# A change to a kernel

A Trainium2 kernel in raw Bass. Each change is traced through the code before it is run; then its result is given, and at the end why.

## The inputs

From the reference program:

~~~python
kernel_name = 'mk_gnn_preln_d4_gnn_r32_5a5eee'
~~~

The reference program's inputs, by name, type and shape:

~~~text
x: float32 [50000, 128]
src: int32 [50000]
dst: int32 [50000]
edge_weight: float32 [50000]
L0_gnn_W1: float32 [128, 128]
L0_gnn_b1: float32 [128]
L0_gnn_W2: float32 [128, 128]
L0_gnn_b2: float32 [128]
L1_gnn_W: float32 [128, 256]
L1_gnn_b: float32 [128]
L2_gnn_W_self1: float32 [128, 256]
L2_gnn_W_neigh1: float32 [128, 256]
L2_gnn_b1: float32 [256]
L2_gnn_W_self2: float32 [256, 128]
L2_gnn_W_neigh2: float32 [256, 128]
L2_gnn_b2: float32 [128]
L3_gnn_We1: float32 [257, 128]
L3_gnn_be1: float32 [128]
L3_gnn_We2: float32 [128, 128]
L3_gnn_be2: float32 [128]
L3_gnn_Wu1: float32 [256, 128]
L3_gnn_bu1: float32 [128]
L3_gnn_Wu2: float32 [128, 128]
L3_gnn_bu2: float32 [128]
L3_gnn_gamma: float32 [128]
L3_gnn_beta: float32 [128]
~~~

## The kernel

This version passes the check below. Parts that the changes do not touch are left out, as marked.

~~~python
from contextlib import ExitStack
import concourse.bass as bass
from concourse import mybir
F32 = mybir.dt.float32
F16 = mybir.dt.float16
I32 = mybir.dt.int32
ALU = mybir.AluOpType
ACT = mybir.ActivationFunctionType
ds = bass.ds
P = 128
NODES = 50000
EDGES = 50000
BLOCKS = 392
TILES = 392
NP = BLOCKS * P
PAD_NODE = NP - 1
FULL = NODES // P
REST = NODES - FULL * P
# ... lines 19 to 22 left out
CH = 4
# ... lines 24 to 26 left out
Q4 = 4
BC = BLOCKS // Q4
GROUPS = BLOCKS // Q4
TURNS = GROUPS // 2
RING = 32
GC = 4
AGR = 52
W4 = Q4 * P
# ... lines 35 to 37 left out
class Chain:
    def __init__(self, eng, sem):
        self.eng, self.sem, self.done, self.i, self.k, self.per = eng, sem, 0, None, 0, 0
# ... lines 41 to 46 left out
    def mark(self, ins):
        ins.then_inc(self.sem, 1)
        if self.i is None:
            self.done += 1
            return self.done
        self.k += 1
        return self.i, self.per, self.done - self.first * self.per + self.k
# ... lines 54 to 57 left out
    def after(self, mark):
        if not isinstance(mark, int):
            mark = mark[0] * mark[1] + mark[2]
        self.eng.wait_ge(self.sem, mark)
    def link(self, ins):
        self.after(self.mark(ins))
def staggered(eng, parts, chain=None, links=0):
    most = max(lag for lag, _ in parts)
    first = max(1, (most + 3) // 2)
    first += (TURNS - first) % 2
    for n in range(2 * first):
        for lag, do in parts:
            if n >= lag:
                do(*divmod(n - lag, 2))
    with eng.Fori(first, TURNS - 1, 2) as i:
        if chain:
            chain.turn(i, 2 * links, first)
        for b in range(4):
            for lag, do in parts:
                back, parity = divmod(b - lag, 2)
                do(i + back, parity)
        if chain:
            chain.over(TURNS)
    for n in range(GROUPS, GROUPS + most):
        for lag, do in parts:
            if n - lag < GROUPS:
                do(*divmod(n - lag, 2))
def program(nc, a, out):
    with ExitStack() as ctx, ExitStack() as early:
        def sb(name, shape, dt=F32):
            return ctx.enter_context(nc.sbuf_tensor(name, shape, dt))
        def tmp(name, shape, dt=F32):
            return early.enter_context(nc.sbuf_tensor(name, shape, dt))
        def sem(name):
            return ctx.enter_context(nc.semaphore(name))
        def pair(name):
            return [sem(f"{name}{k}") for k in range(2)]
# ... lines 95 to 108 left out
        def q(t):
            return t.rearrange("p (j d) -> p j d", j=Q4)
# ... lines 111 to 123 left out
        w1 = sb("w1", [P, P]); w2 = sb("w2", [P, P]); wlT = sb("wlT", [P, 2, P])
        w31 = sb("w31", [P, 2, 2 * P])
        ws1, wn1 = w31[:, 0, :], w31[:, 1, :]
        w42 = sb("w42", [P, 2, 2, P])
        we1 = sb("we1", [P, 2, P])
        wu1 = sb("wu1", [P, 2, P]); wu2 = sb("wu2", [P, P])
        b1col = sb("b1col", [P, 2]); bu1col = sb("bu1col", [P, 1])
        b1bc = sb("b1bc", [P, P]); we1c = sb("we1c", [P, P])
# ... lines 132 to 138 stand in the diff
        iota_i = tmp("iota_i", [P, STEPS], I32); iota_h = tmp("iota_h", [P, BLOCKS], F16)
        upper = tmp("upper", [P, P]); upper_h = tmp("upper_h", [P, P], F16)
        lower_h = tmp("lower_h", [P, P], F16); ones_h = tmp("ones_h", [P, P], F16)
        part_i = tmp("part_i", [P, 1], I32); part_f = tmp("part_f", [P, 1])
        cut_i = tmp("cut_i", [P, TILES], I32)
# ... lines 144 to 152 stand in the diff
        cnt = tmp("cnt", [BC, Q4]); cntk = tmp("cntk", [BC, Q4]); big = tmp("big", [BC, 1])
        pair_in = tmp("pair_in", [BC, Q4, 2]); rho = tmp("rho", [BC, Q4]); before = tmp("before", [BC, Q4])
        before_i = tmp("before_i", [BC, Q4], I32); first = tmp("first", [BC, Q4]); start = tmp("start", [BC, Q4])
        diag = tmp("diag", [BC, Q4, BC]); blk = tmp("blk", [BC, Q4])
        tri = tmp("tri", [BC, BLOCKS]); prec = tmp("prec", [BC, Q4, BLOCKS]); perm = tmp("perm", [BC, Q4, BLOCKS])
# ... lines 158 to 169 left out
        pack = [tmp(f"pack{k}", [P, CH, 4], I32) for k in range(2)]
        e_in = tmp("e_in", [BC, Q4, P * 4], I32); e_f = tmp("e_f", [BC, P]); e_dst = tmp("e_dst", [BC, Q4, P])
        sel = tmp("sel", [BC, 2, STEPS])
        wl = tmp("wl", [P, 2 * P]); we2 = tmp("we2", [P, P]); we2T = tmp("we2T", [P, P]); be2col = tmp("be2col", [P, 1])
# ... lines 174 to 180 stand in the diff
        H = sb("H", [P, 2, 2, W4])
        ES = sb("ES", [P, 2, W4])
        RB = [w42[0:1, :, :, :].rearrange("p h k d -> p (h k d)"), w31[0:1, :, :].rearrange("p h d -> p (h d)")]
        banks = ctx.enter_context(nc.psum_tensor("banks", [P, 8 * W4], F32))
# ... lines 185 to 193 stand in the diff
        s_dg = sem("degree_rank_order"); s_dgt = sem("degree_rows"); s_dgc = sem("degree_rows_read"); s_dr = sem("degree_rows_stored")
        s_tabm = sem("table_products"); s_tabr = sem("table_reads"); s_ge = sem("table_masks")
        s_diag = sem("diag_made"); s_base = sem("rank_bases"); s_rk = sem("rank_onehots")
        s_rank = sem("rank_products"); s_rr = sem("rank_reads"); s_pack = pair("rows_packed")
        s_scat = pair("rows_placed"); s_el = sem("sorted_loaded"); s_ec = sem("sorted_cast")
        s_et = sem("sorted_turned"); s_er = sem("sorted_read"); s_sel = sem("tile_masks"); s_selm = sem("tile_products")
        s_rel = sem("walk_ready"); s_wt = sem("weights_turned"); s_ezero = sem("message_tail_zeroed"); s_tq = sem("message_steps_stored"); s_steps = sem("message_steps_loaded")
        tiles_ready = sem("tiles_ready"); win_done = sem("windows_done"); oh_ready = sem("onehots_ready")
        ev_act = sem("sums_copied"); ev_first = sem("first_sums_copied")
        chunk_in = [sem(f"chunk_gathered{k}") for k in range(RING // GC)]
        idx_own = sem("indices_copied")
        paced = sem("paced")
        link_v = sem("vector_link")
        s_var = sem("variances_made"); s_sd = sem("deviations_made"); s_pre = sem("rows_prepared"); s_ho = sem("rows_normed"); s_tr = sem("rows_turned"); s_ht = sem("turned_copied")
        s_mm = sem("products_made"); s_t1 = sem("table_copied"); s_t2 = sem("state_added")
        s_mma = sem("hidden_products"); s_hid = sem("hidden_made"); s_fin = sem("output_made")
        s_row = sem("rows_scaled")
        s_es = sem("edges_summed"); s_gl = sem("messages_made")
# ... lines 212 to 221 stand in the diff
        def turns(d, w, i=0):
            return i * TURN[w][min(d, 6)] + TURNS * sum(TURN[w][:d])
        def need(eng, s, value):
            if not isinstance(value, int) or value > 0:
                eng.wait_ge(s, value)
        def settled(eng, d):
            for what, sems in (("st", st), ("sv", sv), ("sh", sh)):
                for k in range(2):
                    need(eng, sems[k], turns(d + 1, what))
        why = "counts of edges and blocks bound every entry"
        def entries(eng, table, n, most):
            return [nc.s_assert_within(v, 0, most, skip_runtime_bounds_check_because=why) for v in
                    nc.values_load_multi_w_load_instructions(table, engines=[eng.engine], min_val=0, max_val=most,
                                                             skip_runtime_bounds_check_because=why)[1]]
# ... lines 236 to 241 stand in the diff
        def half_of(d, b, k):
            if d == 4:
                return [ps[7 - 3 * h].rearrange("p (j k d) -> p j k d", j=2, k=2)[:, :, k, :] for h in range(2)]
            return [banks[:, 5 * W4:7 * W4].rearrange("p (j k d) -> p j k d", j=Q4, k=2)[:, :, k, :]]
# ... lines 246 to 248 left out
        def stand(eng):
            eng.sem_inc(paced, 1)
        @block.sync
        def _(sp):
# ... lines 253 to 255 left out
            for t, name in ((src_o, "src"), (dst_o, "dst"), (ew_o, "edge_weight")):
                sp.dma_start(t[0:whole, :], a[name][0:whole * full].rearrange("(p c) -> p c", c=full)).then_inc(s_load, 16)
                sp.dma_start(t[whole:whole + 1, 0:EDGES - whole * full],
                             a[name][whole * full:EDGES].rearrange("(p c) -> p c", p=1)).then_inc(s_load, 16)
# ... lines 260 to 279 left out
            for dst_, src_ in loads:
                sp.dma_start(dst_, src_, allow_slow_non_contiguous=True).then_inc(s_w, 16)
            sp.wait_ge(s_const, 3)
            sp.dma_start(e_d[TILES * P:(TILES + US) * P].rearrange("(t p) d -> p t d", p=P),
# ... lines 284 to 312 stand in the diff
                g = 2 * i + b
                for j, r in enumerate(spots(g)):
                    if isinstance(g, int) and g == GROUPS - 1 and j >= 2:
                        part = slice((j - 2) * (REST // 2), (j - 1) * (REST // 2))
                        sp.dma_start(q(x_rank[g])[part, 2, :], rest(2)[part]).then_inc(sx[b], 16)
                        continue
                    r = nc.s_assert_within(r, 0, (FULL - 1) * P, skip_runtime_bounds_check_because="the last two ranks are the last two blocks")
                    sp.dma_start(q(x_rank[g])[:, j, :], a["x"][ds(r, P), :]).then_inc(sx[b], 16)
            staggered(sp, [(1, store0), (1, by_rank)])
            for k in range(2):
                sp.wait_ge(s_scat[k], 16 * TILES // 2)
# ... lines 324 to 328 left out
            sp.sem_inc(s_tq, 1)
            def placed(d, table, buf, ready, done):
                def do(i, b):
                    g = 2 * i + b
                    sp.wait_ge(ready[0], g + (at(d, ready[1]) + 1))
                    stand(sp)
                    for j, r in enumerate(spots(g)):
                        sp.dma_start(table[ds(r, P), :], q(buf[:, b, :])[:, j, :]).then_inc(done[b], 16)
                return do
            def whole_rows(d, table, buf, ready, done):
                def do(i, b):
                    g = 2 * i + b
                    sp.wait_ge(ready[0], g + (at(d, ready[1]) + 1))
                    stand(sp)
                    sp.dma_start(table[g], Z4(i, b) if buf is H else buf[:, b, :]).then_inc(done[b], 16)
                return do
            def loaded(d, table, buf, free, done):
                def do(i, b):
                    g = 2 * i + b
                    need(sp, free[0], g + (at(d, free[1]) - 1))
                    stand(sp)
                    sp.dma_start(buf[:, b, :] if len(buf.shape) == 3 else buf[:, b, 0, :], table[g]).then_inc(done[b], 16)
                return do
            def kept(d, what, sems):
                for k in range(2):
                    sp.wait_ge(sems[k], turns(d + 1, what))
            staggered(sp, [(0, placed(1, tabs[1], T1, (s_t1, "t1"), st))])
            for k in range(2):
                sp.wait_ge(sx[k], 64 * TURNS)
            def load2(i, b):
# ... lines 359 to 361 left out
                sp.dma_start(XB[:, b, 0:2 * P], x_rank[g][:, 0:2 * P]).then_inc(in_[b], 16)
                if isinstance(g, int) and g == GROUPS - 1:
                    sp.dma_start(q(XB[:, b, :])[0:REST, 2, :], rest(2)).then_inc(in_[b], 16)
                    return
                sp.dma_start(XB[:, b, 2 * P:4 * P], x_rank[g][:, 2 * P:4 * P]).then_inc(in_[b], 16)
# ... lines 367 to 370 left out
            def placed5(i, b):
# ... lines 372 to 376 left out
                for j, r in enumerate(spots(g)):
                    sp.dma_start(pairs.rearrange("(n k) d -> n k d", k=2)[ds(r, P), :, :], T12[:, b, :, j * P:(j + 1) * P]).then_inc(st[b], 16)
# ... lines 379 to 396 left out
            def load_edges(i, b):
                w = 2 * i + b
                for k in range(2):
                    if isinstance(w, int):
                        sp.wait_ge(est[k], 16 * min((w + 5 - k) // 2, TURNS))
# ... lines 402 to 407 left out
                sp.dma_start(M[:, (2 + b) * US:(3 + b) * US, :], e_d[ds(t0, US * P), :].rearrange("(t p) d -> p t d", p=P)).then_inc(etl[b], 16)
# ... lines 409 to 434 left out
        def _(pool):
# ... lines 436 to 441 left out
            nc.gpsimd.iota(iota_i[:], [[1, STEPS]], base=0, channel_multiplier=0).then_inc(s_const, 1)
            nc.gpsimd.iota(part_i[:], [[1, 1]], base=0, channel_multiplier=1).then_inc(s_const, 1)
            pool.wait_ge(s_const, 4)
            nc.gpsimd.affine_select(out=ident[:], in_=zero[:], compare_op=ALU.not_equal, fill=1.0, base=0,
                                    pattern=[[-1, P]], channel_multiplier=1).then_inc(s_const, 1)
            nc.gpsimd.affine_select(out=upper[:], in_=zero[:], compare_op=ALU.is_ge, fill=1.0, base=0,
                                    pattern=[[-1, P]], channel_multiplier=1).then_inc(s_const, 1)
            pool.wait_ge(s_const, 6)
            nc.gpsimd.affine_select(out=dmat[:], in_=ident[:], compare_op=ALU.not_equal, fill=-1.0, base=1,
                                    pattern=[[-1, P]], channel_multiplier=1).then_inc(s_const, 1)
            pool.wait_ge(s_const, 7)
            nc.gpsimd.affine_select(out=dmat[:], in_=dmat[:], compare_op=ALU.not_equal, fill=1.0, base=1 - P,
                                    pattern=[[-1, P]], channel_multiplier=1).then_inc(s_const, 1)
            with pool.Fori(0, CHUNKS // 2) as i:
                for b in range(2):
                    pool.wait_ge(s_pack[b], i + 1)
                    stand(pool)
                    for j in range(CH):
                        nc.gpsimd.indirect_dma_start(
                            out=edges, out_offset=bass.IndirectOffsetOnAxis(ap=pos_i[b][:, j:j + 1], axis=0),
                            in_=pack[b][:, j, :], in_offset=None).then_inc(s_scat[b], 16)
# ... lines 463 to 466 left out
            def lists(turn, h, both):
                col = turn * (16 * GC) + h * (8 * GC)
# ... lines 469 to 473 left out
            def phase(ph, table):
                for k in range(2):
                    pool.wait_ge(st[k], turns(ph + 1, "st"))
                edge = ph == 5
                per = 2 if edge else RING // GC
                def arrived(c, turn):
# ... lines 480 to 486 left out
                    pool.sem_inc(tiles_ready, GC)
                def chunk(turn, c, free, between=None):
# ... lines 489 to 492 left out
                    if free is not None:
                        pool.wait_ge(*free)
# ... lines 495 to 535 left out
                phase(ph, pairs if ph == 5 else tabs[ph % 2])
        @block.scalar
        def _(act):
            def copy(dst_, src_):
                return nc.scalar.activation(dst_, src_, ACT.Copy)
# ... lines 541 to 559 stand in the diff
                    last.then_inc(s_ho, 1)
                return do
            def deviations(d, free):
                def do(i, b):
                    g = 2 * i + b
                    act.wait_ge(s_var, g + (at(d, "var") + 1))
                    need(act, free[0], g + free[1] - 1)
                    stand(act)
                    nc.scalar.activation(SD[:, b, :], MV[:, b, :, 1], ACT.Sqrt, bias=epsc[:, 0:1]).then_inc(s_sd, 1)
                return do
            def turned(d):
                def do(i, b):
                    g = 2 * i + b
                    act.wait_ge(s_tr, g + (at(d, "tr") + 1))
                    if d in (4, 6):
                        need(act, s_mma, g + (at(d, "mma") - 1))
                    elif d != 3:
                        need(act, s_mm, g + (at(d, "mm") - 1))
                    if d in (3, 5):
                        need(act, sh[b], turns(d, "sh", i))
                    stand(act)
                    copy(HT[:, b, :], ps[3] if d == 0 else pt).then_inc(s_ht, 1)
                return do
            def turned_stored(d, table):
                def do(i, b):
                    g = 2 * i + b
                    act.wait_ge(s_ht, g + (at(d, "ht") + 1))
                    stand(act)
                    act.dma_start(table[g], HT[:, b, :]).then_inc(sh[b], 16)
                return do
            def product(d):
                def do(i, b):
                    g = 2 * i + b
                    act.wait_ge(s_mm, g + (at(d, "mm") + 1))
                    need(act, st[b], turns(d, "st", i))
                    stand(act)
                    from_ = [q(ps[6 + b] if d == 0 else ps[5 + b])] if d < 2 else half_of(d, b, 0)
                    for part, bank in zip(parts_of(d, T1[:, b, :]), from_):
                        last = copy(part, bank)
                    last.then_inc(s_t1, 1)
                return do
            def sums(ph):
                def do(i, b):
                    w = 2 * i + b
                    spot = entries(act, tab_a[0:1, ds(w, 1), :].rearrange("o w k -> o (w k)"), 4, AGR * W4)
                    spot[0:2] = [nc.s_assert_within(x, 0, 3 * W4, skip_runtime_bounds_check_because=why) for x in spot[0:2]]
                    act.wait_ge(win_done, w + (WINS * ph + 1))
                    used = "var" if ph + 1 in (2, 3, 5) else "pre"
                    need(act, s_var if used == "var" else s_pre, w + (at(ph + 1, used) - 2))
                    need(act, ev_act, w + WINS * ph)
                    stand(act)
                    copy(AG[:, ds(spot[2], W4)], banks[:, ds(spot[0], W4)]).then_inc(ev_first, 1)
                    copy(AG[:, ds(spot[3], W4)], banks[:, ds(spot[1], W4)]).then_inc(ev_act, 1)
# ... lines 613 to 619 stand in the diff
                    nc.scalar.activation(sg_lo[:, c, :], iota_f[:, 0:P], ACT.Sign, bias=slo[:, ds(col, 1)])
                    nc.scalar.activation(sg_hi[:, c, :], iota_f[:, 0:BLOCKS], ACT.Sign, bias=shi[:, ds(col, 1)]).then_inc(s_sg, 1)
            act.wait_ge(s_sb, 1)
# ... lines 623 to 644 stand in the diff
            staggered(act, [(0, sums(0)), (2, turned(1)), (1, normed(1, Z)), (3, product(1))])
            settled(act, 1)
            staggered(act, [(4, normed(2, None)), (1, sums(1)), (4, turned(2)), (5, product(2)), (3, deviations(2, (s_pre, at(2, "pre"))))])
            settled(act, 2)
            staggered(act, [(1, sums(2)), (3, deviations(3, (s_pre, at(3, "pre")))), (5, turned(3)), (3, normed(3, None)), (5, turned_stored(3, h3_d))])
            def hidden4(i, b):
# ... lines 651 to 655 left out
                nc.scalar.activation(H[:, b, 1, :], ps[6], ACT.Relu, bias=b1col[:, 1:2]).then_inc(s_hid, 1)
# ... lines 657 to 665 left out
            def hidden6(i, b):
# ... lines 667 to 670 left out
                nc.scalar.activation(H[:, b, 1, :], ps[5], ACT.Gelu, bias=bu1col[:, 0:1]).then_inc(s_hid, 1)
            def copied6(i, b):
# ... lines 673 to 677 left out
                copy(T1[:, b, :], held(i, b)).then_inc(s_pre, 1)
# ... lines 679 to 681 left out
        def _(pe):
            mm = nc.tensor.matmul
            pe.wait_ge(s_cv, 4)
            pe.wait_ge(s_w, 16 * (NLOADS - 1))
            for h in range(2):
                nc.tensor.transpose(ps[6][:, h * P:(h + 1) * P], wl[:, h * P:(h + 1) * P], ident[:, :])
            nc.tensor.transpose(ps[6][:, 2 * P:3 * P], we2[:, :], ident[:, :]).then_inc(s_wt, 1)
# ... lines 689 to 703 stand in the diff
            mm(ps[5][:, 0:BLOCKS], dmat[:, :], steps_c[:, :], start=True, stop=True).then_inc(s_df, 1)
            pe.wait_ge(s_deg, 2)
            for k in range(Q4):
                last = mm(ps[2][0:BC, k:k + 1], deg[:, k * BC:(k + 1) * BC], ones[:, 0:1], start=True, stop=True)
# ... lines 708 to 740 left out
            def ranked(i, b):
                g = 2 * i + b
                for k in range(CH):
                    c = b * CH + k
                    bank = ps[4 + c % 2][:, 0:BLOCKS]
                    pe.wait_ge(s_rk, g * CH + (k + 1))
                    pe.wait_ge(s_rr, g * CH + (k + 1))
                    mm(bank, ones_h[:, :], oh_bk[:, (c - 1) % (2 * CH), :], start=False, stop=False, skip_group_check=True)
                    mm(bank, lower_h[:, :], oh_bk[:, (c - 2) % (2 * CH), :], start=False, stop=False, skip_group_check=True)
                    mm(bank, upper_h[:, :], oh_bk[:, c, :], start=False, stop=False, skip_group_check=True).then_inc(s_rank, 1)
            def turn_rows(d, src_):
                def do(i, b):
                    g = 2 * i + b
                    if d in (4, 6):
                        pe.wait_ge(s_pre, g + (at(d, "pre") + 1))
                    else:
                        pe.wait_ge(s_ho, g + (at(d, "ho") + 1))
                    need(pe, s_ht, g + at(d, "ht"))
                    if d == 4:
                        need(pe, s_t1, g + (at(4, "t1") - 2))
                        need(pe, s_t2, g + (at(4, "t2") - 2))
                    for j in range(Q4):
                        last = nc.tensor.transpose(q(ps[3] if d == 0 else pt)[:, j, :], q(src_[:, b, :])[:, j, :], ident[:, :])
                    last.then_inc(s_tr, 1)
                return do
            def products(d, w):
                def do(i, b):
                    g = 2 * i + b
                    pe.wait_ge(s_ht, g + (at(d, "ht") + 1))
                    need(pe, s_t1, g + at(d, "t1") - (1 if d < 2 else 0))
                    if d in (2, 5):
                        need(pe, s_t2, g + at(d, "t2"))
                    for j in range(Q4):
                        lhs = q(HT[:, b, :])[:, j, :]
                        if d < 2:
                            last = mm(q(ps[6 + b] if d == 0 else ps[5 + b])[:, j, :], lhs, w, start=True, stop=True)
                        else:
                            half = ps[5 + j // 2][:, (j % 2) * 2 * P:(j % 2 + 1) * 2 * P]
# ... lines 779 to 785 stand in the diff
                w = TABW[kind]
                if kind >= 2:
                    pe.wait_ge(s_tabr, kind - 1)
                for c in range(Q4):
                    pe.wait_ge(s_ge, n + 1)
                    n += 1
                    mm(ps[6 + kind % 2][:, 0:w], ones[0:BC, :], ge[:, 0:w], start=(c == 0), stop=(c == Q4 - 1)).then_inc(s_tabm, 1)
# ... lines 793 to 807 left out
            def walk(ph):
# ... lines 809 to 815 left out
                def do(i, b):
# ... lines 817 to 826 left out
                    if ph < 5:
                        pe.wait_ge(tiles_ready, ((v[15] >> 16) & 511) + (TILES * ph + 1))
# ... lines 829 to 843 left out
            def hidden4(i, b):
                g = 2 * i + b
                pe.wait_ge(s_ht, g + (at(4, "ht") + 1))
                pe.wait_ge(in_[b], turns(4, "in", i) + 16)
# ... lines 848 to 852 left out
            def out4(i, b):
                g = 2 * i + b
                pe.wait_ge(s_hid, g + (at(4, "hid") + 1))
                pe.wait_ge(s_ht, g + (at(4, "ht") + 3) if not isinstance(g, int) else at(4, "ht") + min(g + 3, GROUPS))
# ... lines 857 to 865 left out
            def hidden6(i, b):
                g = 2 * i + b
                pe.wait_ge(s_ht, g + (at(6, "ht") + 1))
                pe.wait_ge(in_[b], turns(6, "in", i) + 32)
# ... lines 870 to 875 left out
                mm(ps[5], cm[:, :], RB[b], start=False, stop=True).then_inc(s_mma, 1)
# ... lines 877 to 883 left out
        @block.vector
        def _(dve):
            v = nc.vector
            chain = Chain(dve, link_v)
# ... lines 888 to 895 stand in the diff
            v.tensor_copy(part_f[:], part_i[:])
            v.tensor_copy(upper_h[:], upper[:])
            v.tensor_copy(ones_h[:], ones[:])
            link(v.memset(zero_h[:], 0.0))
# ... lines 900 to 905 stand in the diff
                link(v.tensor_scalar(cut_i[:], t[:], 7, None, ALU.logical_shift_right))
                link(v.tensor_copy(hi[:, 0:TILES], cut_i[:]))
            v.tensor_scalar(slo[:], slo[:], -1.0, 0.5, ALU.mult, ALU.add)
            link(v.tensor_scalar(shi[:], shi[:], -1.0, 0.5, ALU.mult, ALU.add))
            dve.sem_inc(s_sb, 1)
            dve.wait_ge(s_w, 16 * (NLOADS - 1))
            dve.sem_inc(s_cv, 1)
# ... lines 913 to 920 left out
            def spread(d, b, src_, into=None):
                for j in range(Q4):
                    last = v.bn_stats(ST[:, b, j, :], q(src_)[:, j, :])
                link(last)
                stand(dve)
                for j in range(Q4):
                    last = v.bn_aggr(MV[:, b, j, :] if into is None else into[j], ST[:, b, j, :])
                return last
            def hist(i, b):
                g = 2 * i + b
                for c in range(CH):
                    col = g * CH + c
# ... lines 933 to 944 stand in the diff
            v.memset(sg_hi, 0.0)
            dve.wait_ge(s_deg, 2)
            for k in range(Q4):
                v.tensor_scalar(blk[:, k:k + 1], part_f[0:BC, :], float(k * BC), None, ALU.add)
            link(v.tensor_scalar(big[:, :], part_f[0:BC, :], float((Q4 - 1) * BC + 1 - FULL), 0.0, ALU.add, ALU.max))
            link(v.tensor_scalar(big[:, :], big[:, :], float(1 << 20), None, ALU.mult))
            dve.wait_ge(s_df, 1)
# ... lines 952 to 958 stand in the diff
            link(v.tensor_copy(cnt[:, :], ps[2][0:BC, 0:Q4]))
            v.tensor_copy(cntk[:, 0:Q4 - 1], cnt[:, 0:Q4 - 1])
            v.tensor_tensor(cntk[:, Q4 - 1:Q4], cnt[:, Q4 - 1:Q4], big[:, :], ALU.add)
            v.memset(pair_in[:, :, 0], 1.0)
# ... lines 963 to 975 left out
            dve.sem_inc(s_pr, 1)
# ... lines 977 to 995 left out
            v.tensor_copy(degr[:, :], ps[0][:, 0:BLOCKS]).then_inc(s_dg, 1)
            dve.wait_ge(s_dg, 1)
            v.tensor_scalar(ndr[:, :], degr[:, :], 1.0, None, ALU.max).then_inc(s_clamp, 1)
# ... lines 999 to 1001 left out
            v.tensor_copy(dgT[:, :], ps[3][0:BC, :]).then_inc(s_dgc, 1)
            def rank_onehot(col, c):
                v.tensor_scalar(oh_bk[:, c % (2 * CH), :], iota_h[:, :], dhi[:, ds(col, 1)], None, ALU.is_equal).then_inc(s_rk, 1)
            dve.wait_ge(s_base, 1)
# ... lines 1006 to 1033 stand in the diff
                for c in range(Q4):
                    if n:
                        dve.wait_ge(s_tabm, n)
                    n += 1
                    col = (first if kind == 2 else start)[:, c:c + 1]
                    v.tensor_scalar(ge[:, 0:TABW[kind]], iota_f[0:BC, lo:lo + TABW[kind]], col, None, ALU.is_ge).then_inc(s_ge, 1)
# ... lines 1040 to 1043 left out
                else:
                    ins = v.scalar_tensor_tensor(ls_row[:, :], got[0:1, 0:TILES], -1.0, iota_f[0:1, 0:TILES], ALU.add, ALU.add)
                link(ins)
                dve.sem_inc(s_tabr, 1)
# ... lines 1048 to 1087 left out
            for n in range(3 * Q4):
# ... lines 1089 to 1100 left out
                if k == 1:
                    v.tensor_scalar(dstT[:, part], got, 2.0, 1.0, ALU.mult, ALU.add).then_inc(s_er, 1)
                else:
                    v.tensor_copy((srcT, dstT, ewT)[k][:, part], got).then_inc(s_er, 1)
            for c in range(Q4):
                if c:
                    dve.wait_ge(s_selm, 2 * c - 1)
                v.tensor_scalar(sel[:, 0, :], t_bc[:, :], blk[:, c:c + 1], None, ALU.is_equal).then_inc(s_sel, 1)
                if c:
                    dve.wait_ge(s_selm, 2 * c)
                v.tensor_scalar(sel[:, 1, :], b_row[0:BC, :], rho[:, c:c + 1], None, ALU.is_equal).then_inc(s_sel, 1)
# ... lines 1112 to 1116 left out
            dve.sem_inc(s_rel, 1)
# ... lines 1118 to 1122 left out
            def onehots(ph):
                def do(i, b):
                    w = 2 * i + b
                    need(dve, win_done, w + (WINS * ph - 1))
                    lanes = (lanes_p if ph in (0, 1, 2, 4) else lane[:, :]).rearrange("p (o d) -> p o d", o=1).broadcast_to([P, US, P])
                    ids = dstrel[:, ds(w * US, US)].rearrange("p (s o) -> p s o", o=1).broadcast_to([P, US, P])
                    v.tensor_tensor(OH[:, b * US:(b + 1) * US, :], lanes, ids, ALU.is_equal).then_inc(oh_ready, 1)
# ... lines 1130 to 1148 left out
            def walked(d, col, bias):
                marks = {}
                def roots(i, b):
# ... lines 1152 to 1172 left out
                def stats(i, b):
# ... lines 1174 to 1185 left out
            def added(d, other, done, what):
                def do(i, b):
                    g = 2 * i + b
                    dve.wait_ge(s_t1, g + (at(d, "t1") + 1))
                    need(dve, done[b], turns(d, what, i))
                    for part, bank, more in zip(parts_of(d, T2[:, b, :]), half_of(d, b, 1), other(i, b)):
                        last = v.tensor_tensor(part, bank, more, ALU.add)
                    last.then_inc(s_t2, 1)
                return do
            settled(dve, 1)
            roots, offsets, biased, summed_rows, stats, variances = walked(2, ndr, b2_p)
# ... lines 1197 to 1199 left out
            roots, offsets, biased, summed_rows, stats, variances = walked(3, rdr, lb_p)
# ... lines 1201 to 1214 left out
            roots, offsets, biased, summed_rows, stats, variances = walked(5, rdr, None)
# ... lines 1216 to 1267 left out
~~~

## The check

Each version is built for the chip and then run in the instruction-level simulator with its race detector on. The run must end, and the outputs must be finite and agree with the reference within bounds. A version can fail by a data race, a semaphore race, a deadlock, NaN or inf, wrong values, a read of memory that it has not written, or a refusal by the build. The simulator fills memory that was never written with NaN and refuses most reads of bytes that still belong to an earlier tile.

## Change 1, to the kernel above

~~~diff
--- before.py
+++ after.py
@@ -132,7 +132,7 @@
         wm = sb("wm", [P, P]); cm = sb("cm", [1, P])
         b2bc = sb("b2bc", [P, P]); gam = sb("gam", [P, P]); bet = sb("bet", [P, P]); lbbc = sb("lbbc", [P, P])
         sb2bc = sb("sb2bc", [P, P]); be1bc = sb("be1bc", [P, P]); bu2bc = sb("bu2bc", [P, P])
-        XB = sb("XB", [P, 2, W4]); Z = sb("Z", [P, 2, W4]); HO = sb("HO", [P, 2, W4]); HT = sb("HT", [P, 2, W4])
+        XZ = sb("XZ", [P, 4, W4]); XB = XZ[:, 0:2, :]; Z = XZ[:, 2:4, :]; HO = sb("HO", [P, 2, W4]); HT = sb("HT", [P, 2, W4])
         T12 = sb("T12", [P, 2, 2, W4]); T1 = T12[:, :, 0, :]; T2 = T12[:, :, 1, :]; src2T = sb("src2T", [P, TILES], I32)
         MV = sb("MV", [P, 2, Q4, 2]); ST = sb("ST", [P, 2, Q4, 6]); SC = sb("SC", [P, 2, Q4]); BI = sb("BI", [P, 2, Q4]); SD = sb("SD", [P, 2, Q4]); epsc = sb("epsc", [P, 1])
         src_o = tmp("src_o", [P, TILES], I32); dst_o = tmp("dst_o", [P, TILES], I32); ew_o = tmp("ew_o", [P, TILES])
@@ -144,9 +144,8 @@
         slo = tmp("slo", [P, TILES]); shi = tmp("shi", [P, TILES])
         dlo = tmp("dlo", [P, TILES]); dhi = tmp("dhi", [P, TILES + 1])
         oh_lo = tmp("oh_lo", [P, 4, P], F16); oh_hi = tmp("oh_hi", [P, 4, BLOCKS], F16)
-        sg_lo = tmp("sg_lo", [P, 4, P], F16)
+        sg_lo = tmp("sg_lo", [P, 4, P], F16); edge4 = tmp("edge4", [P, TILES, 4], I32)
         steps_c = tmp("steps_c", [P, BLOCKS]); steps_d2 = tmp("steps_d2", [P, BLOCKS]); dmat = tmp("dmat", [P, P])
-        mvx = tmp("mvx", [P, BLOCKS, 2])
         oh_bk = tmp("oh_bk", [P, 2 * CH, BLOCKS], F16)
         junk = tmp("junk", [P, 2, BLOCKS])
         deg = tmp("deg", [P, BLOCKS]); dego = tmp("dego", [P, BLOCKS]); degr = tmp("degr", [P, BLOCKS]); dclamp = tmp("dclamp", [P, BLOCKS])
@@ -174,7 +173,6 @@
         ones = tmp("ones", [P, P]); zero = tmp("zero", [P, P])
         iota_f = tmp("iota_f", [P, STEPS]); nsrc = tmp("nsrc", [P, BLOCKS]); tab_q = tmp("tab_q", [1, WINS, STEPW], I32)
         sg_hi = oh_bk[:, CH:2 * CH, :]
-        sdx, scx, bix = steps_d2, steps_c, dclamp
         early.close()
         AG = sb("AG", [P, (AGR + 1) * W4])
         M = sb("M", [P, RING, P]); OH = sb("OH", [P, 2 * US, P])
@@ -185,9 +183,9 @@
         ps = [banks[:, k * W4:(k + 1) * W4] for k in range(8)]
         pt = ps[4]
         lanes_p, b1_p, b2_p, lb_p = (ps[7][:, k * P:(k + 1) * P] for k in range(4))
-        s_clamp = sem("degrees_clamped"); s_pow = sem("roots_made"); s_norm = sem("norms_made"); s_sb = sem("sign_biases_made"); s_sg = sem("signs_made"); s_df = sem("steps_differenced"); s_const = sem("consts_made"); s_cv = sem("consts_cast"); s_load = sem("edges_loaded")
+        s_clamp = sem("degrees_clamped"); s_pow = sem("roots_made"); s_sb = sem("sign_biases_made"); s_sg = sem("signs_made"); s_df = sem("steps_differenced"); s_const = sem("consts_made"); s_cv = sem("consts_cast"); s_load = sem("edges_loaded")
         s_pad = sem("padding_set"); s_w = sem("weights_loaded")
-        s_oh = sem("hist_onehots"); s_hist = sem("hist_columns")
+        s_oh = sem("hist_onehots"); s_so = sem("source_onehots"); s_hist = sem("hist_columns")
         s_deg = sem("degrees_read"); s_cnt = sem("block_counts")
         s_cd = sem("count_diag"); s_cr = sem("count_rows"); s_pr = sem("precedence"); s_ro = sem("rank_sums")
         s_pm = sem("permutation"); s_dt = sem("degrees_turned"); s_dd = sem("degrees_turned_read"); s_dp = sem("degrees_permuted")
@@ -212,10 +210,10 @@
         in_ = pair("rows_loaded"); late = pair("late_loaded")
         st = pair("table_stored"); sv = pair("state_stored"); sh = pair("turned_stored"); sx = pair("x_copied")
         est = pair("messages_stored"); etl = pair("messages_loaded")
-        ONE = {"pre": [0] + [1] * 6, "var": [1, 0, 1, 1, 0, 1, 1], "sd": [0, 0, 1, 1, 0, 1, 1], "ho": [1, 1, 1, 1, 0, 1, 0], "tr": [1] * 7, "ht": [1] * 7,
+        ONE = {"pre": [1] * 7, "var": [1, 0, 1, 1, 0, 1, 1], "sd": [1, 0, 1, 1, 0, 1, 1], "ho": [1, 1, 1, 1, 0, 1, 0], "tr": [1] * 7, "ht": [1] * 7,
                "mm": [1, 1, 1, 0, 1, 1, 1], "t1": [1, 1, 1, 0, 1, 1, 0], "t2": [0, 0, 1, 0, 1, 1, 0],
                "row": [0, 0, 1, 1, 0, 1, 0], "mma": [0, 0, 0, 0, 1, 0, 1], "hid": [0, 0, 0, 0, 1, 0, 1]}
-        TURN = {"in": [64, 0, 32, 16, 16, 16, 32], "late": [0, 0, 0, 0, 16, 0, 16], "st": [16, 64, 64, 64, 64, 64, 64],
+        TURN = {"in": [32, 0, 32, 16, 16, 16, 32], "late": [0, 0, 0, 0, 16, 0, 16], "st": [16, 64, 64, 64, 64, 64, 64],
                 "sv": [0, 0, 16, 16, 16, 16, 0], "sh": [0, 0, 0, 16, 0, 16, 0]}
         def at(d, w):
             return GROUPS * sum(ONE[w][:d])
@@ -236,6 +234,11 @@
         def held(i, b):
             k = i % (AGR // 2)
             return AG[:, ds(k * (2 * W4) + b * W4, W4)]
+        def rows_of(i, b):
+            k = i % 2
+            return XZ[:, :, :].rearrange("p k d -> p (k d)")[:, ds(k * (2 * W4) + b * W4, W4)]
+        def by_vector(b):
+            return CH - 1 - b
         def Z4(i, b):
             k = i % 2
             return H[:, :, :, :].rearrange("p k b d -> p (k b d)")[:, ds(k * (2 * W4) + b * W4, W4)]
@@ -284,29 +287,12 @@
                          zero[:, :].rearrange("p (t d) -> p t d", t=1).broadcast_to([P, US, P])).then_inc(s_ezero, 16)
             def rest(d):
                 return a["x"][FULL * P:NODES] if d < 6 else out[FULL * P:NODES]
-            x_rows = a["x"][0:(GROUPS - 1) * W4].rearrange("(g j p) d -> g p j d", j=Q4, p=P)
-            def rows_for(free):
-                def do(i, b):
-                    load0(i, b, free)
-                return do
-            def load0(i, b, free):
-                g = 2 * i + b
-                need(sp, free, g - 1)
-                stand(sp)
-                if not isinstance(g, int) or g < GROUPS - 1:
-                    for h in range(2):
-                        sp.dma_start(q(XB[:, b, :])[:, 2 * h:2 * h + 2, :], x_rows[g][:, 2 * h:2 * h + 2, :]).then_inc(in_[b], 16)
-                    return
-                r0 = (GROUPS - 1) * W4
-                sp.dma_start(q(XB[:, b, :])[:, 0:2, :], a["x"][r0:r0 + 2 * P].rearrange("(j p) d -> p j d", p=P)).then_inc(in_[b], 16)
-                sp.dma_start(q(XB[:, b, :])[0:REST, 2, :], rest(0)).then_inc(in_[b], 16)
             def store0(i, b):
                 sp.wait_ge(s_t1, 2 * i + b + 1)
                 stand(sp)
                 sp.dma_start(rows(tabs[0], 2 * i + b), q(T1[:, b, :])).then_inc(st[b], 16)
             def spots(g):
                 return entries(sp, tab_s[0:1, ds(g * Q4, Q4)], Q4, (BLOCKS - 1) * P)
-            staggered(sp, [(1, rows_for(s_var))])
             sp.wait_ge(s_dgc, 1)
             sp.dma_start(deg_row.rearrange("(k c) p -> c k p", k=Q4), q(dgT[:, :])).then_inc(s_dr, 16)
             def by_rank(i, b):
@@ -541,19 +527,14 @@
             def normed(d, src_):
                 def do(i, b):
                     g = 2 * i + b
-                    if d == 0:
-                        act.wait_ge(in_[b], i * 32 + (TURNS * 32 + 32))
-                    else:
-                        act.wait_ge(s_pre, g + (at(d, "pre") + 1))
+                    act.wait_ge(s_pre, g + (at(d, "pre") + 1))
                     need(act, s_tr, g + (at(d, "tr") - 1))
                     if d == 3:
                         need(act, st[b], turns(3, "st", i))
                     stand(act)
                     for j in range(Q4):
-                        cell = q(Z4(i, b) if d in (2, 3, 5) else src_[:, b, :])[:, j, :]
-                        if d == 0:
-                            last = nc.scalar.activation(q(HO[:, b, :])[:, j, :], cell, ACT.Relu, bias=bix[:, ds(g * Q4 + j, 1)], scale=scx[:, ds(g * Q4 + j, 1)])
-                        elif d == 1:
+                        cell = q(rows_of(i, b) if d == 0 else Z4(i, b) if d in (2, 3, 5) else src_[:, b, :])[:, j, :]
+                        if d == 1:
                             last = nc.scalar.activation(q(HO[:, b, :])[:, j, :], cell, ACT.Relu, bias=0.0, scale=nsr[:, ds(g * Q4 + j, 1)])
                         else:
                             last = nc.scalar.activation(q(HO[:, b, :])[:, j, :], cell, ACT.Relu, bias=BI[:, b, j:j + 1], scale=SC[:, b, j:j + 1])
@@ -613,7 +594,7 @@
                 return do
             def signs(i, b):
                 g = 2 * i + b
-                for c in range(CH):
+                for c in range(by_vector(b)):
                     col = g * CH + c
                     need(act, s_hist, col - 3)
                     stand(act)
@@ -623,22 +604,23 @@
             staggered(act, [(0, signs)])
             act.wait_ge(s_clamp, 1)
             for t in (nsrc, nsr, ndr):
-                nc.scalar.activation(t[:, :], t[:, :], ACT.Sqrt)
-            nc.scalar.activation(sdx[:, :], mvx[:, :, 1], ACT.Sqrt, bias=epsc[:, 0:1]).then_inc(s_pow, 1)
-            act.wait_ge(s_norm, 1)
+                last = nc.scalar.activation(t[:, :], t[:, :], ACT.Sqrt)
+            last.then_inc(s_pow, 1)
             x_rows = a["x"][0:(GROUPS - 1) * W4].rearrange("(g j p) d -> g p j d", j=Q4, p=P)
             def rows0(i, b):
                 g = 2 * i + b
-                need(act, s_ho, g - 1)
+                need(act, s_ho, g - 3)
+                need(act, s_var, g - 1)
                 stand(act)
+                into = q(rows_of(i, b))
                 if not isinstance(g, int) or g < GROUPS - 1:
                     for h in range(2):
-                        act.dma_start(q(XB[:, b, :])[:, 2 * h:2 * h + 2, :], x_rows[g][:, 2 * h:2 * h + 2, :]).then_inc(in_[b], 16)
+                        act.dma_start(into[:, 2 * h:2 * h + 2, :], x_rows[g][:, 2 * h:2 * h + 2, :]).then_inc(in_[b], 16)
                     return
                 r0 = (GROUPS - 1) * W4
-                act.dma_start(q(XB[:, b, :])[:, 0:2, :], a["x"][r0:r0 + 2 * P].rearrange("(j p) d -> p j d", p=P)).then_inc(in_[b], 16)
-                act.dma_start(q(XB[:, b, :])[0:REST, 2, :], a["x"][FULL * P:NODES]).then_inc(in_[b], 16)
-            staggered(act, [(5, product(0)), (4, turned(0)), (3, normed(0, XB)), (1, rows0)])
+                act.dma_start(into[:, 0:2, :], a["x"][r0:r0 + 2 * P].rearrange("(j p) d -> p j d", p=P)).then_inc(in_[b], 16)
+                act.dma_start(into[0:REST, 2, :], a["x"][FULL * P:NODES]).then_inc(in_[b], 16)
+            staggered(act, [(7, product(0)), (6, turned(0)), (5, normed(0, None)), (1, rows0), (3, deviations(0, (s_pre, at(0, "pre"))))])
             act.wait_ge(s_rel, 1)
             act.wait_ge(s_tq, 17)
             settled(act, 0)
@@ -689,15 +671,19 @@
             pe.wait_ge(s_wt, 2)
             mm(ps[7][:, 0:P], we2T[:, :], wu1[:, 1, :], start=True, stop=True)
             mm(ps[7][0:1, P:2 * P], be2col[:, :], wu1[:, 1, :], start=True, stop=True).then_inc(s_wt, 1)
-            for k in range(2):
+            for k in (0, 1, 4):
                 mm(ps[k][:, 0:BLOCKS], zero_h[:, 0:P], oh_bk[:, 0, :], start=True, stop=False, skip_group_check=True)
             def counted(i, b):
                 g = 2 * i + b
+                mine = by_vector(b)
                 for c in range(CH):
                     pe.wait_ge(s_oh, g * CH + (c + 1))
                     mm(ps[1][:, 0:BLOCKS], oh_lo[:, c, :], oh_hi[:, c, :], start=False, stop=False, skip_group_check=True)
-                    pe.wait_ge(s_sg, g * CH + (c + 1))
-                    mm(ps[0][:, 0:BLOCKS], sg_lo[:, c, :], sg_hi[:, c, :], start=False, stop=False, skip_group_check=True).then_inc(s_hist, 1)
+                    if c < mine:
+                        pe.wait_ge(s_sg, i * 5 + (b * 3 + c + 1))
+                    else:
+                        pe.wait_ge(s_so, i * 3 + (b + c - mine + 1))
+                    mm(ps[0 if c < mine else 4][:, 0:BLOCKS], sg_lo[:, c, :], sg_hi[:, c, :], start=False, stop=False, skip_group_check=True).then_inc(s_hist, 1)
             staggered(pe, [(0, counted)])
             pe.wait_ge(s_const, 8)
             pe.wait_ge(s_deg, 1)
@@ -779,7 +765,7 @@
                             last = mm(half, lhs, w, start=True, stop=True)
                     last.then_inc(s_mm, 1)
                 return do
-            staggered(pe, [(0, ranked), (2, products(0, w1[:, :])), (1, turn_rows(0, HO))])
+            staggered(pe, [(0, ranked), (7, products(0, w1[:, :])), (6, turn_rows(0, HO))])
             pe.wait_ge(s_t1, GROUPS)
             n = 0
             for kind in range(3):
@@ -888,8 +874,7 @@
             link = chain.link
             v.memset(oh_bk[:], 0.0)
             v.memset(dhi[:, TILES:TILES + 1], 0.0)
-            for k in range(2):
-                v.memset(pack[k][:], 0)
+            v.memset(edge4[:, :, 3], 0)
             dve.wait_ge(s_const, 6)
             v.tensor_copy(iota_f[:], iota_i[:]).then_inc(s_cv, 1)
             v.tensor_copy(iota_h[:], iota_i[:, 0:BLOCKS]).then_inc(s_cv, 1)
@@ -900,6 +885,8 @@
             v.tensor_tensor(lower_h[:], ones_h[:], upper_h[:], ALU.subtract).then_inc(s_cv, 1)
             dve.wait_ge(s_cv, 3)
             dve.wait_ge(s_load, 96)
+            for f, t in enumerate((src_o[:, :], dst_o[:, :], ew_o[:, :].bitcast(I32))):
+                v.tensor_copy(edge4[:, :, f], t)
             for t, lo, hi in ((src_o, slo, shi), (dst_o, dlo, dhi)):
                 link(v.tensor_scalar(cut_i[:], t[:], P - 1, None, ALU.bitwise_and))
                 link(v.tensor_copy(lo[:], cut_i[:]))
@@ -933,12 +920,10 @@
                     need(dve, s_hist, col - 3)
                     v.tensor_scalar(oh_lo[:, c, :], iota_h[:, 0:P], dlo[:, ds(col, 1)], None, ALU.is_equal)
                     v.tensor_scalar(oh_hi[:, c, :], iota_h[:, :], dhi[:, ds(col, 1)], None, ALU.is_equal).then_inc(s_oh, 1)
-            def pre0(i, b):
-                g = 2 * i + b
-                dve.wait_ge(in_[b], i * 32 + 32)
-                link(spread(0, b, XB[:, b, :]))
-                v.tensor_copy(mvx[:, ds(g * Q4, Q4), :], MV[:, b, :, :]).then_inc(s_var, 1)
-            staggered(dve, [(0, hist), (1, pre0)], chain, 2)
+                    if c >= by_vector(b):
+                        v.tensor_scalar(sg_lo[:, c, :], iota_h[:, 0:P], slo[:, ds(col, 1)], 0.5, ALU.add, ALU.is_equal)
+                        v.tensor_scalar(sg_hi[:, c, :], iota_h[:, :], shi[:, ds(col, 1)], 0.5, ALU.add, ALU.is_equal).then_inc(s_so, 1)
+            staggered(dve, [(0, hist)])
             dve.wait_ge(s_hist, TILES)
             v.tensor_copy(steps_c[:, :], ps[0][:, 0:BLOCKS]).then_inc(s_deg, 1)
             v.tensor_copy(deg[:, :], ps[1][:, 0:BLOCKS]).then_inc(s_deg, 1)
@@ -952,7 +937,7 @@
             link(v.tensor_copy(steps_d2[:, :], ps[5][:, 0:BLOCKS]))
             v.tensor_tensor(dego[:, 1:BLOCKS], steps_d2[:, 1:BLOCKS], steps_d2[:, 0:BLOCKS - 1], ALU.subtract)
             link(v.tensor_tensor(dego[:, 0:1], steps_d2[:, 0:1], steps_d2[:, BLOCKS - 1:BLOCKS], ALU.add))
-            link(v.tensor_scalar(dego[:, :], dego[:, :], 0.25, None, ALU.mult))
+            link(v.scalar_tensor_tensor(dego[:, :], dego[:, :], 0.25, ps[4][:, 0:BLOCKS], ALU.mult, ALU.add))
             dve.sem_inc(s_deg, 1)
             v.tensor_scalar(nsrc[:, :], dego[:, :], 1.0, None, ALU.max)
             dve.wait_ge(s_cnt, 1)
@@ -1006,28 +991,52 @@
             rank_onehot(0, 0)
             dve.sem_inc(s_rr, 2)
             dve.wait_ge(s_pow, 1)
-            link(v.reciprocal(nsrc[:, :], nsrc[:, :]))
             v.reciprocal(nsr[:, :], nsr[:, :])
             v.reciprocal(ndr[:, :], ndr[:, :])
-            link(v.reciprocal(scx[:, :], sdx[:, :]))
-            link(v.tensor_tensor(scx[:, :], scx[:, :], nsrc[:, :], ALU.mult))
-            link(v.scalar_tensor_tensor(bix[:, :], mvx[:, :, 0], -1.0, scx[:, :], ALU.mult, ALU.mult))
-            dve.sem_inc(s_norm, 1)
-            def rank(i, b):
-                g = 2 * i + b
-                for k in range(CH):
+            link(v.reciprocal(nsrc[:, :], nsrc[:, :]))
+            def rank(k):
+                def do(i, b):
+                    g = 2 * i + b
                     c = b * CH + k
                     rank_onehot(g * CH + (k + 1), c + 1)
                     dve.wait_ge(s_rank, g * CH + (k + 1))
                     v.tensor_tensor_reduce(junk[:, c % 2, :], ps[4 + c % 2][:, 0:BLOCKS], oh_bk[:, c, :], 1.0, 0.0,
                                            ALU.mult, ALU.add, posf[:, c:c + 1]).then_inc(s_rr, 1)
+                return do
+            marks0 = {}
+            def stats0(i, b):
+                dve.wait_ge(in_[b], turns(0, "in", i) + 32)
+                for j in range(Q4):
+                    last = v.bn_stats(ST[:, b, j, :], q(rows_of(i, b))[:, j, :])
+                marks0["stats"] = chain.mark(last)
+            def variances0(i, b):
+                chain.after(marks0["stats"])
+                stand(dve)
+                for j in range(Q4):
+                    last = v.bn_aggr(MV[:, b, j, :], ST[:, b, j, :])
+                last.then_inc(s_var, 1)
+            def roots0(i, b):
+                g = 2 * i + b
+                dve.wait_ge(s_sd, g + 1)
+                need(dve, s_ho, g - 1)
+                marks0["roots"] = chain.mark(v.reciprocal(SC[:, b, :], SD[:, b, :]))
+            def scales0(i, b):
+                g = 2 * i + b
+                chain.after(marks0["roots"])
+                stand(dve)
+                marks0["scales"] = chain.mark(v.tensor_tensor(SC[:, b, :], SC[:, b, :], nsrc[:, ds(g * Q4, Q4)], ALU.mult))
+            def offsets0(i, b):
+                chain.after(marks0["scales"])
+                v.scalar_tensor_tensor(BI[:, b, :], MV[:, b, :, 0], -1.0, SC[:, b, :], ALU.mult, ALU.mult).then_inc(s_pre, 1)
+            def placed_rows(i, b):
+                g = 2 * i + b
                 dve.wait_ge(s_rr, g * CH + (CH + 2))
                 need(dve, s_scat[b], i * (16 * CH))
                 stand(dve)
-                for f, t in enumerate((src_o[:, :], dst_o[:, :], ew_o[:, :].bitcast(I32))):
-                    v.tensor_copy(pack[b][:, :, f], t[:, ds(g * CH, CH)])
+                v.tensor_copy(pack[b][:, :, :], edge4[:, ds(g * CH, CH), :])
                 v.tensor_copy(pos_i[b][:, :], posf[:, b * CH:(b + 1) * CH]).then_inc(s_pack[b], 1)
-            staggered(dve, [(0, rank)])
+            staggered(dve, [(0, rank(0)), (4, roots0), (0, rank(1)), (3, stats0), (4, scales0), (0, rank(2)), (3, variances0), (4, offsets0),
+                            (0, rank(3)), (0, placed_rows)], chain, 3)
             n = 0
             for kind in range(3):
                 lo = 512 * kind if kind < 2 else 0
~~~

### Trace

1. Hunks in order.
- XB and Z become views of one `XZ` [P,4,512].
- `edge4` replaces `mvx`; `sdx, scx, bix` go.
- `s_norm` goes, `s_so` comes.
- `ONE["pre"][0]` and `ONE["sd"][0]` become 1; `TURN["in"][0]` becomes 32.
- `rows_of` and `by_vector` are added.
- SP loses its first x pass.
- `normed(0)` uses SC/BI and rows_of.
- ACT makes 3 or 2 sign columns per group, and its phase 0 pipeline becomes lags 7, 6, 5, 1, 3.
- PE zeroes ps[4] too, splits the source counts over ps[0] and ps[4], and takes lags 7 and 6.
- DVE fills edge4, makes exact one-hots, adds ps[4] to dego, splits `rank`, and interleaves stats, variances, roots, scales and offsets.

2. Sign and one-hot counts. `by_vector(0)`=3 and `by_vector(1)`=2 are the columns ACT makes, despite the name. PE waits `i*5 + (b*3+c+1)`: turn 0 gives 1,2,3 then 4,5; turn 1 starts at 6. ACT makes 5 per turn. s_so waits: b=0,c=3 gives 1; b=1,c=2,3 gives 2,3; turn 1 gives 4. DVE makes 1+2 per turn. Turn 48 ends at 245 and 147, total 392 = TILES. All match.

3. Can ACT and DVE collide in sg_lo slot 2, ACT's for b=0 and DVE's for b=1? DVE's write of column col follows `need(dve, s_hist, col - 3)`, so PE has finished col-4, which it read only after its s_sg wait. ACT has the same guard in the other direction. Ordered both ways.

4. Values. slo = 0.5-lo, so `iota + slo == 0.5` holds exactly when iota = lo; small integers are exact in fp16 and the ALU is fp32. shi works likewise. Does the circular difference still work on a subset of columns? For one edge, column 0 of dmat gives s[0]+s[127]: 2 if lo=0, otherwise 0. Both axes give 4 per edge, and 0.25 restores 1, edge by edge, so any subset works. ps[4] holds plain counts in the same layout and is added after the scaling. Correct.

5. PSUM bank 4. The zeroing matmul has start=True, and later ones have start=False and accumulate: the Trainium skill's PSUM page says the first clears the bank's written bits and sets them on its own 392 columns. DVE reads ps[4] after `dve.wait_ge(s_hist, TILES)`, while the next printed PE writes go to ps[5] and ps[2]. `ranked` also uses ps[4] with start=False; its opening matmul is in left-out lines, but `ranked` needs rank bases built from `cnt`, which DVE copies only after the linked dego. One PSUM and one SBUF tensor input is legal for VectorE.

6. oh_bk. DVE writes sg_hi (slots 4..7) in the histogram. `v.memset(sg_hi, 0.0)` follows on the same engine, after PE's last product is required. `ranked` for c=0 of turn 0 reads slots 7 and 6 as zero, as before.

7. edge4. Column 3 gets `memset(edge4[:, :, 3], 0)`; columns 0..2 are copied after `dve.wait_ge(s_load, 96)`, six DMAs at 16. Nothing printed alters src_o, dst_o or ew_o afterwards; cut_i receives the masks. Links that follow complete after these writes. The placed_rows copy of [P,4,4] fills all of pack[b], so the dropped pack memset is covered. Reuse waits `s_scat[b] >= i*64`, four DMAs a turn. SBUF grows 6272-3136 = 3136 bytes in the temporary set, which shares space with AG (108544 bytes) and M; the total cannot be formed, though the printed temporaries look well below those.

8. Row ring. Group g uses slot (i%2, b), that is g mod 4. `rows0` waits s_ho ≥ g-3 (normed g-4 finished) and s_var ≥ g-1 (stats g-2 finished). At g=4: s_ho≥1, s_var≥3. The slot's readers are finished, and the previous in_[b] load has fully landed before the next is issued, so 32(i+1) means one thing. Group 97 (i=48, b=1) uses slot 1 and leaves part unloaded; group 93 wrote that slot earlier, so its bytes are finite. Its load is issued outside the Fori: the last body step is n=97, and lag 1 gives g=96. Index `i+back` stays at least 5-4=1 on ACT and 3-2=1 on DVE, so the modulus is of a positive number.

9. variances0(g+2) overwrites MV[b] at DVE step g+5. roots0(g) at step g+4 waited `s_sd >= g+1`, so ACT's deviations(g) read is over, and offsets0(g) ran in step g+4, ahead of stats0(g+2), whose mark variances0(g+2) waits for with `chain.after(marks0["stats"])`. SD[b] is rewritten after s_pre ≥ g-1, so roots0(g-2) is done. SC and BI are rewritten after s_ho ≥ g-1, so normed(g-2) is done. nsrc is linked after its reciprocal. (x-mean)·rstd·nsrc is the old scale and offset.

10. Chain. Each step marks roots, stats and scales: 3, so per=6 a turn. DVE most=4 gives first=3; Fori turns 3,5,...,47, 23 bodies of 12 marks = 276 = 46·6. Every `after` uses a mark from its own step. The prologue counts actual marks through `done`. What `over` does is in left-out lines, but it served the same shape before. Closed.

11. Deadlock, at step n. DVE: roots0(n-4) needs deviations(n-4), ACT step n-1, and normed(n-6), ACT n-1; stats0(n-3) needs rows0(n-3), ACT n-2. PE: ranked(n) needs DVE's one-hots, the first from step n-1; products(n-7) needs turned(n-7), ACT n-1; turn_rows(n-6) needs normed(n-6), ACT n-1. ACT: product(n-7) and turned(n-6) need PE step n; normed(n-5) needs offsets0(n-5), DVE n-1; rows0(n-1) and deviations(n-3) need variances0(n-3), DVE n. Does DVE n wait for ACT n? No, only earlier ACT steps, and PE n needs only ACT n-1. For startup, rows0(0) waits on nothing. `rank` alternates with `ranked` as before: s_rr starts at 2, and placed_rows waits 4g+6. No cycle.

12. Phase borders. `at` gains GROUPS for sd from d=1, matching deviations(0)'s 98 increments; s_pre's 98 come from offsets0. in_ holds 32·49 per parity, matching 32 per turn. Consumers of sd are in left-out lines and are assumed to use `at`. Is Z, read by ACT in phase 0, overwritten too early in phase 1? Its phase 1 contents derive from `sums(0)`, issued by ACT after all normed(0). XB is reloaded on SP only after the phase 1 placements, later still. The removed SP pass took only in_ increments and s_var waits with it; x_rows is redefined on ACT.

13. Forecast. No fault follows from the printed lines. The riskiest access is the rows0 DMA into the four-slot ring, closed by `need(act, s_ho, g - 3)` with `need(act, s_var, g - 1)`. What remains uncertain is left-out users of the removed names and of ps[4]. A pass is expected.

Verdict before the run: it passes the check (chance of passing: 87 in 100).

### Result

The version passed the check. It also gave the right result on a Trainium2 chip.

## Why change 1 passed

A near version failed with a semaphore race:

~~~text
SemaphoreRace: DVE (I-27455) waits for semaphore $181 rows_loaded0 >= 32, which can be met by Activation (I-9549) (incremented it to 16), Activation (I-9550) (incremented it to 32) and also by Activation (I-9555) (incremented it to 48), Activation (I-9556) (incremented it to 64): on hardware the wait may pass after either.
~~~

From that version to this one:

~~~diff
--- before.py
+++ after.py
@@ -611,4 +611,5 @@
                 g = 2 * i + b
                 need(act, s_ho, g - 3)
+                need(act, s_var, g - 1)
                 stand(act)
                 into = q(rows_of(i, b))
~~~

`rows0` loads x into four slots, `XZ` through `rows_of`, but only two semaphores count the loads, `in_[b]`, by parity of the group. `need(act, s_ho, g - 3)` protects the slots alone: for groups 0 to 3 it asks for nothing. Group 2's two DMAs could then be in flight beside group 0's, on the same semaphore.

`stats0` waits for `turns(0, "in", i) + 32`, which is 32 for group 0. The near version's message names this pair: I-9549 and I-9550 bring `rows_loaded0` to 16 and 32 (likely group 0), and I-9555 and I-9556 to 48 and 64 (likely group 2).

`need(act, s_var, g - 1)` keeps it right. Group 2 needs `s_var` at 1, an increment of `variances0` for group 0. That follows `chain.after(marks0["stats"])`, hence the completed `stats0` and its passed wait. In general, group g is issued only after the statistics of group g-2, the previous user of that semaphore.

The message states the ambiguity. The Trainium skill's DMA page gives the chip's reason: two DMAs in flight that share a semaphore let early engine completions of the later one fill the earlier one's count.

The trace in hindsight. Step 8 decided it: it paired `need(act, s_ho, g - 3)` with `need(act, s_var, g - 1)` and noted that the previous `in_[b]` load has fully landed before the next is issued, "so 32(i+1) means one thing". The near run confirms that this is what the second wait buys.

Step 12 is false where it says the removed SP pass "took only in_ increments and s_var waits with it": `load0` also ran `stand(sp)`, a `sem_inc` on `paced`, once per group.

Steps 5, 10 and 12 leaned on left-out lines: the matmul that opens `ranked`'s banks, `over`, and the phase 1 writers of Z and consumers of `sd`. Step 13 left open unseen users of the removed names and of `ps[4]`. The build, the simulator run and the correct chip run show no fault from any of them in this version.

To carry over. When a load ring gets more slots than it has completion semaphores, check the semaphore's reuse apart from the slot's: the next load on a semaphore must be ordered after the consumer's wait for the previous one, or after the increments which that wait counts.
